# A change to a kernel

A Trainium2 kernel in raw Bass. Each change is traced through the code before it is run; then its result is given, and at the end why.

## The inputs

From the reference program:

~~~python
kernel_name = 'mk_adj_ffn_d2_adj_r2_f5fae4'
~~~

The reference program's inputs, by name, type and shape:

~~~text
x: float32 [1354, 256]
adj: float32 [1354, 1354]
L0_gnn_W: float32 [256]
L0_ffn_ln1_g: float32 [256]
L0_ffn_ln1_b: float32 [256]
L0_ffn_ln2_g: float32 [256]
L0_ffn_ln2_b: float32 [256]
L0_ffn_wq: float32 [256, 256]
L0_ffn_bq: float32 [256]
L0_ffn_wk: float32 [256, 256]
L0_ffn_bk: float32 [256]
L0_ffn_wv: float32 [256, 256]
L0_ffn_bv: float32 [256]
L0_ffn_wo: float32 [256, 256]
L0_ffn_bo: float32 [256]
L0_ffn_router_w: float32 [256, 8]
L0_ffn_router_b: float32 [8]
L0_ffn_w1: float32 [8, 256, 1024]
L0_ffn_b1: float32 [8, 1024]
L0_ffn_w2: float32 [8, 1024, 256]
L0_ffn_b2: float32 [8, 256]
L1_gnn_W: float32 [256, 256]
L1_gnn_attn_l: float32 [256, 1]
L1_gnn_attn_r: float32 [256, 1]
L1_ffn_Wg: float32 [256, 8]
L1_ffn_bg: float32 [8]
L1_ffn_W1: float32 [8, 256, 1024]
L1_ffn_b1: float32 [8, 1024]
L1_ffn_W2: float32 [8, 1024, 256]
L1_ffn_b2: float32 [8, 256]
~~~

## The kernel

This version passes the check below. Parts that the changes do not touch are left out, as marked.

~~~python
from contextlib import ExitStack
import numpy as np
import concourse.bass as bass
from concourse import mybir
F32 = mybir.dt.float32
F32R = mybir.dt.float32r
BF16 = mybir.dt.bfloat16
I32 = mybir.dt.int32
ALU = mybir.AluOpType
ACT = mybir.ActivationFunctionType
AX_X = mybir.AxisListType.X
P = 128
N = 1354
D = 256
DT = D // P
T = -(-N // P)
NP = T * P
LAST = N - (T - 1) * P
H = 8
DK = D // H
QC = 452
QB = 4
# ... lines 23 to 25 left out
NC4 = NP // QB
# ... lines 27 to 56 left out
SCALE = float(1.0 / np.sqrt(np.float32(DK)))
# ... lines 58 to 68 left out
X_PARTS = ((0, 4), (4, 8), (8, T))
C_ID = 0
# ... lines 71 to 103 left out
def build_program(nc, a, out):
    with ExitStack() as ctx:
# ... lines 106 to 116 left out
        x_res = place("x_res", [T, D])
# ... lines 118 to 136 left out
        stats = place("stats", [T, 6])
# ... lines 138 to 185 left out
        v_st = [place(f"v_st{i}", [T, 2 * DK]) for i in range(2)]
# ... lines 187 to 191 left out
        hid_hi = place("hid_hi", [T, D], F32R)
# ... lines 193 to 249 left out
        ident = const[:, C_ID:C_ID + P]
# ... lines 251 to 303 left out
        ps = ctx.enter_context(nc.psum_tensor("ps", [P, 8, 512], F32))
# ... lines 305 to 326 left out
        s_x = [sem(f"x_loaded{n}") for n in range(len(X_PARTS))]
        s_const = sem("const_loaded")
# ... lines 329 to 342 left out
        s_g0_row = sem("graph0_row_done")
        s_x1 = sem("x1_ready")
        s_stat = sem("x1_moments_ready")
# ... lines 346 to 352 left out
        s_qk_out = [sem(f"qk_written{i}") for i in range(3)]
# ... lines 354 to 454 left out
        qk_chunks = [(hi_d, lo_d, mt, c) for mt in range(DT) for hi_d, lo_d in ((q_hi_d, q_lo_d), (k_hi_d, k_lo_d))
                     for c in range(QB)]
        HALF = len(qk_chunks) // 2
        def qk_bank(n):
            return n if n < HALF else 3 + (n - HALF) % 5
        def qk_pieces(n):
            hi_d, lo_d, mt, c = qk_chunks[n]
            if hi_d is q_hi_d or c < QB - 1:
# ... lines 463 to 469 left out
        W1 = slice(0, DT * F)
        W2 = slice(DT * F, B1AT)
# ... lines 472 to 479 left out
        block = ctx.enter_context(nc.Block())
        GROUPS = [range(third * T + sum(PARTS[:n]), third * T + sum(PARTS[:n + 1]))
                  for third in range(H * THIRDS) for n in range(len(PARTS))]
        TURN = [(h + 1) * CHUNKS + h + min(4 if h else 2, (H - 1 - h) * CHUNKS) for h in range(H)]
        SLOTS = H * CHUNKS + H
        def chunk_of(slot):
            return divmod(slot - sum(at < slot for at in TURN), CHUNKS)
        FILL = TURN[0] + 7
        BESIDE = 4
        AHEAD = 14
        def slots_by(phase):
            return min(SLOTS, FILL + -(-SLOTS * (phase + 1) // len(GROUPS)) + min(phase + 1, AHEAD))
        YT_AT = 3
        @block.sync
        def _(sp):
            for n, (lo, hi) in enumerate(X_PARTS):
                sp.dma_start(x_res[:, lo:hi, :], a["x"][lo * P:hi * P, :].rearrange("(t p) d -> p t d", p=P)).then_inc(s_x[n], 16)
            sp.dma_start(const[:, :], a["const"]).then_inc(s_const, 16)
            sp.dma_start(rows[:, :, :].rearrange("p a d -> p (a d)"),
                         a["rows"].partition_broadcast(P)).then_inc(s_const, 16)
            adj = a["adj_t"].rearrange("(t p) n -> t p n", p=P)
            for j in range(3):
                sp.dma_start(adj0[j][:, :], adj[j]).then_inc(s_adj0[j], 16)
            for name, dst in (("vecs", vecs[:, :]), ("w_attn", w_attn[:, :, :, :]), ("w_graph", w_graph[:, :, 0:D]),
                              ("w_graph_t", w_graph_t[:, :, :]), ("attn_lr", attn_lr[:, :, :]),
                              ("w_router", w_router[:, :, :, :]), ("b2_l1", b2_l1[:, :])):
                sp.dma_start(dst, a[name]).then_inc(s_wts, 16)
            sp.dma_start(b1_l1[:, :, :], a["w_l1"][:, :, B1AT:W1COLS]).then_inc(s_wts, 16)
            def load_row(slots, loaded, readers, j, k):
                sp.wait_ge(readers, j - 2)
                sp.dma_start(slots[k][:, :], adj[j]).then_inc(loaded[k], 16)
            for j in range(3, T):
                load_row(adj0, s_adj0, s_alo, j, j % 3)
            sp.wait_ge(s_zero, 1)
            sp.dma_start(x0_d[0:P, :], zeros[:, 0:D]).then_inc(s_zfill, 16)
            sp.dma_start(x1_d[0:P, :], zeros[:, :]).then_inc(s_zfill, 16)
            sp.wait_ge(s_g0_row, ROWS0_DONE)
            for e in range(2):
                sp.dma_start(w_l0[e][:, :], a["w_l0"][e]).then_inc(s_w0[e], 16)
            def store_qk(n):
                hi_d, lo_d, mt, c = qk_chunks[n]
                there = (slice(mt * P, mt * P + P), slice(c * NC4, c * NC4 + NC4))
                sp.wait_ge(s_qk_hi, n + 1)
                sp.dma_start(hi_d[there], proj_hi[n % 3].bitcast(F32)[:, :]).then_inc(s_qk_out[n % 3], 16)
                sp.wait_ge(s_qk_lo, n + 1)
                sp.dma_start(lo_d[there], proj_lo[n % 3].bitcast(F32)[:, :]).then_inc(s_qk_out[n % 3], 16)
# ... lines 526 to 538 stand in the diff
                sp.dma_start(v_st[k][:, :, 0:DK], v_all[:, :, h * DK:(h + 1) * DK]).then_inc(s_v_st[k], 16)
            def load_max(h):
# ... lines 541 to 547 stand in the diff
            load_values(1, 1)
            for n in range(HALF, 2 * HALF):
                store_qk(n)
            load_max(0)
            load_stack(2)
            def store_third(h, third):
                rows_at = slice((h % 4) * DK, (h % 4 + 1) * DK)
                cols = slice(third * QC, (third + 1) * QC)
                n = h * THIRDS + third
                if n == 0:
                    sp.wait_ge(s_pad, 1)
                sp.wait_ge(s_cr, PRIMED + n + 1)
                for b, dst in enumerate((ctx_even, den_even, ctx_odd, den_odd)):
                    sp.dma_start(dst[rows_at, h // 4, cols],
                                 ctx_raw[n % 2][b * DK:(b + 1) * DK, :]).then_inc(s_cout[n % 2], 16)
            for h in range(H):
                if h >= 1:
                    if h + 2 < H:
                        if h + 2 == H // 2:
                            stored(2 * HALF)
                        sp.wait_ge(s_s2, h * UNITS)
                        load_stack(h + 2)
                    store_third(h - 1, 2)
                    if h + 1 < H:
                        load_values((h + 1) % 2, h + 1)
                store_third(h, 0)
                if h + 1 < H:
                    load_max(h + 1)
                if h + 1 < H:
                    store_third(h, 1)
            sp.wait_ge(s_norm_act, normed_act(3))
            sp.dma_start(x0_d[P:P + NP, :].rearrange("(t p) d -> p t d", p=P), nat[:, :, :]).then_inc(s_rows0, 16)
            def experts(i, last):
                for k in range(2):
                    e = i * 2 + k
                    if not last:
                        sp.wait_ge(s_w1lo, e + 1)
                        sp.wait_ge(s_w2lo, e + 1)
                        sp.dma_start(w_l0[k][:, :], a["w_l0"][bass.ds(e + 2, 1), :, :]
                                     .rearrange("a p n -> p (a n)")).then_inc(s_w0[k], 16)
                    sp.wait_ge(s_yo, PRIMED + e + 1)
                    sp.dma_start(ys0_d[bass.ds(e * CAPP, (CT - 1) * P), :].rearrange("(c p) d -> p c d", p=P),
                                 y0[k][:, 0:CT - 1, :]).then_inc(s_ys[k], 16)
                    sp.dma_start(ys0_d[bass.ds(e * CAPP + (CT - 1) * P, CREM), :],
                                 y0[k][0:CREM, CT - 1, :]).then_inc(s_ys[k], 16)
            with sp.Fori(0, E // 2 - 1) as i:
# ... lines 594 to 616 left out
            sp.dma_start(out[0:whole, :].rearrange("(t p) d -> p t d", p=P), x_res[:, 0:T - 1, :]).then_inc(s_sum0, 16)
            sp.dma_start(out[whole:N, :], x_res[0:LAST, T - 1, :]).then_inc(s_sum0, 16)
            sp.wait_ge(s_te, 1)
            sp.wait_ge(s_w1, 32)
            for e in range(RING, E):
                due = sp.value_load(ends_due[0:1, e - RING:e - RING + 1], min_val=PRIMED + 1, max_val=PRIMED + TILES1)
                sp.wait_ge(s_y1_ps, due)
                for c in range(PIECES):
                    cols = slice(c * SLOTCOLS // PIECES, (c + 1) * SLOTCOLS // PIECES)
# ... lines 626 to 629 left out
        def _(pool):
# ... lines 631 to 635 left out
            for k in range(2):
                pool.memset(v_st[k][:, 0:T - 1, DK:2 * DK], 1.0).then_inc(s_vz, 1)
                pool.memset(v_st[k][:, T - 1, DK:2 * DK], 0.0).then_inc(s_vz, 1)
            pool.wait_ge(s_vz, 5)
            for k in range(2):
                pool.memset(v_st[k][0:LAST, T - 1, DK:2 * DK], 1.0).then_inc(s_vz, 1)
            for k in range(3):
                pool.memset(k_st[k].bitcast(F32)[3 * DK:3 * DK + 2, :], 1.0).then_inc(s_kone, 1)
            pool.wait_ge(s_vz, 7)
            pool.wait_ge(s_kone, 3)
            pool.wait_ge(s_const, 32)
            pool.wait_ge(s_wts, WTS)
            pool.tensor_scalar(center[:, 0, :], ident, -1.0 / D, None, ALU.add)
            pool.memset(center[:, 1, :], -1.0 / D)
            pool.memset(head_sums[:, :, 0:P - DK], 0.0)
            for k in range(2):
                pool.tensor_tensor(head_sums[:, k, P - DK:P], ident[:, (1 - k) * DK:(2 - k) * DK],
                                   ident[:, (3 - k) * DK:(4 - k) * DK], ALU.add)
# ... lines 654 to 660 left out
            for n in range(HALF, 2 * HALF):
# ... lines 662 to 680 left out
            for n in range(PARTS1):
# ... lines 682 to 690 left out
                for half in (slice(0, SPLIT // 2), slice(SPLIT // 2, SPLIT)):
# ... lines 692 to 726 left out
                if t >= 3:
                    pool.wait_ge(s_x1_ps, t - 2)
                    pool.wait_ge(s_goal, t - 2)
                pool.indirect_dma_start(
                    out=x1t[t % 3][:, :], out_offset=None, in_=x1_d[:, :],
                    in_offset=bass.IndirectOffsetOnAxis(ap=goal[:, t:t + 1], axis=0),
                    bounds_check=P + NP - 1, oob_is_err=False).then_inc(s_x1l[t % 3], 16)
            pool.wait_ge(s_rows1, 16)
            pool.wait_ge(s_idx, GOALS_READY)
            for t in range(5):
                load_rows1(t)
            pool.wait_ge(s_sum0, 32)
            pool.wait_ge(s_te, 1)
            for t in range(TILES1):
                if t + 5 < TILES1:
                    load_rows1(t + 5)
                pool.wait_ge(s_y1, PRIMED + t + 1)
                if t:
                    pool.wait_ge(s_sum, t * 16)
                pool.indirect_dma_start(
                    out=out[:, :], out_offset=bass.IndirectOffsetOnAxis(ap=out_row[:, t:t + 1], axis=0),
                    in_=y1t[t % 2][:, :], in_offset=None, bounds_check=N - 1, oob_is_err=False,
                    compute_op=ALU.add).then_inc(s_sum, 16)
        @block.scalar
        def _(act):
            def root(k):
                act.wait_ge(s_var, k)
                act.activation(std[:, :], var[:, :], ACT.Sqrt).then_inc(s_std, 1)
            def turned(r, g, b):
                for n in range(3):
                    lo, hi = 4 * n * P, min(4 * n + 4, T) * P
                    act.wait_ge(s_tr, tr_before(r) + 2 * n + 1)
                    if g is None:
                        act.activation(nt[:, 0, lo:hi], ps[:, 2 * n, 0:hi - lo], ACT.Identity).then_inc(s_tr_act, 1)
                    else:
                        act.activation(nt[:, 0, lo:hi], ps[:, 2 * n, 0:hi - lo], ACT.Identity,
                                       bias=vecs[:, b:b + 1], scale=vecs[:, g:g + 1]).then_inc(s_tr_act, 1)
            def normed(k, src, dst):
                act.wait_ge(s_rstd, k)
                for t in range(1, T, 2):
                    act.activation(dst[:, t, :], src[:, t, :], ACT.Identity, bias=shift[:, t:t + 1],
                                   scale=rstd[:, t:t + 1]).then_inc(s_norm_act, 1)
            root(1)
            normed(1, x_res, nat)
            for j in range(T):
                act.wait_ge(s_adj0[j % 3], 16 * (j // 3 + 1))
# ... lines 773 to 778 stand in the diff
            root(3)
            normed(2, x_res, nat)
            act.wait_ge(s_wts, WTS)
            turned(0, V_G1, V_B1)
            def qk_high(n):
                act.wait_ge(s_qk_ps, n + 1)
                if n >= 3:
                    act.wait_ge(s_qk_out[n % 3], 32 * (n // 3))
                for lo, hi, bank in qk_pieces(n):
                    if n >= HALF:
                        act.activation(proj[n % 3][:, lo:hi], ps[:, bank, 0:hi - lo], ACT.Identity, bias=qk_bias(n))
                    last = act.activation(proj_hi[n % 3][:, lo:hi], ps[:, bank, 0:hi - lo], ACT.Identity, bias=qk_bias(n))
                last.then_inc(s_qk_hi, 1)
            for n in range(HALF):
                qk_high(n)
            def exps(g):
                act.wait_ge(s_s2, g + 1)
                if g >= 8:
                    act.wait_ge(s_av, PRIMED + g - 7)
                act.activation(expo[g % 8][:, :], ps[:, 3 + g % 3, 0:QC], ACT.Exp, scale=SCALE).then_inc(s_exp, 1)
            def copy_third(n):
                act.wait_ge(s_av, PRIMED + (n + 1) * T)
                act.wait_ge(s_cout[n % 2], PRIMED + n // 2 * 64)
                act.activation(ctx_raw[n % 2][:, :], ps[:, 6 + n % 2, 0:QC], ACT.Identity).then_inc(s_cr, 1)
            for t in range(T):
                act.activation(u[:, t, :], x_res[:, t, :], ACT.Identity, bias=shift_u[:, t:t + 1],
                               scale=rstd_u[:, t:t + 1]).then_inc(s_u1, 1)
            act.wait_ge(s_ones, 1)
            act.activation(psum_e[:, 0:1], ones[:, 0:1], ACT.Exp).then_inc(s_table, 1)
            for n in range(HALF, 2 * HALF):
                qk_high(n)
            act.wait_ge(s_table, 2)
            for k in range(3):
                act.wait_ge(s_qk_out[k], 32 * len(range(k, 2 * HALF, 3)))
            for j, group in enumerate(GROUPS):
                for g in group:
                    exps(g)
                if j and j % len(PARTS) == 0:
                    copy_third(j // len(PARTS) - 1)
            copy_third(H * THIRDS - 1)
            def weights_high(k, loaded):
                act.wait_ge(s_w0[k], loaded)
                for w in (W1, W2):
                    act.activation(w_hi[k][:, w], w_l0[k][:, w], ACT.Identity).then_inc(s_whi, 1)
            def root_table():
                act.activation(std[:, 0:1], ones[:, 0:1], ACT.Sqrt).then_inc(s_table, 1)
            def raw_copies(r, lo, hi):
                for t in range(lo, hi):
                    act.wait_ge(s_tr, tr_before(r) + t + 1)
                    act.activation(nt[:, :, t * P:(t + 1) * P], ps[:, 4 + t % 2, 0:DT * P].rearrange("p (c n) -> p c n", n=P),
                                   ACT.Identity).then_inc(s_tr_act, 1)
            def normed_all(k, src, dst):
                for t in range(T):
                    act.activation(dst[:, t, :], src[:, t, :], ACT.Identity, bias=shift[:, t:t + 1],
# ... lines 833 to 841 left out
            def rows_out(e, k, written):
                act.wait_ge(s_yo_ps, PRIMED + e + 1)
                act.wait_ge(s_ys[k], PRIMED + written)
                act.activation(y0[k][:, 0:2, :], ps[:, 6, :].rearrange("p (s d) -> p s d", d=D), ACT.Identity)
                act.activation(y0[k][0:CREM, 2, :], ps[0:CREM, 7, 0:D], ACT.Identity).then_inc(s_yo, 1)
            def expert0(i, k, first=False, more=True):
# ... lines 848 to 861 left out
                for c in range(DT):
                    last = act.activation(y0_t[:, c, :], ps[:, 4 + c, 0:CAPP], ACT.Identity, bias=w_l0_b2[k][:, c:c + 1])
# ... lines 864 to 872 left out
            def normed_group(n):
# ... lines 874 to 877 left out
                for t in range(lo + 1, hi, 2):
                    act.activation(nat[:, t, :], x_res[:, t, :], ACT.Identity, bias=shift[:, t:t + 1],
                                   scale=rstd[:, t:t + 1]).then_inc(s_norm_act, 1)
            def turned_group(n):
                lo, hi = ROW_GROUPS[n]
                for c in range(DT):
                    act.wait_ge(s_tr, tr_before(2) + 2 * n + c + 1)
                    act.activation(nt[:, c, lo * P:hi * P], ps[:, TURN_BANKS[n] + c, 0:(hi - lo) * P],
                                   ACT.Identity).then_inc(s_tr_act, 1)
# ... lines 887 to 909 left out
            def positive(j, k):
                act.activation(wgt[k][:, :], pq_rows[:, 0, :], ACT.Identity,
# ... lines 912 to 933 left out
            raw_copies(3, 3, T)
            act.wait_ge(s_table, 4)
            root(8)
            act.wait_ge(s_lg, 2)
            act.activation(probs[:, :, :], lg[:, :, :], ACT.Exp).then_inc(s_pexp, 1)
            normed_all(5, x_res, sent[:, :, 0:D])
            act.wait_ge(s_small, COMB_TURNED)
            for n in range(3):
                lo, hi = 4 * n * P, min(4 * n + 4, T) * P
                last = act.copy(comb_t[:, lo:hi], ps[0:E, n, 0:hi - lo])
            last.then_inc(s_combt, 1)
            act.activation(std[:, 0:1], ones[:, 0:1], ACT.Gelu_apprx_tanh)
            act.wait_ge(s_te, 1)
            def gelu1(t, k, first=False):
                e = act.value_load(tile_expert[0:1, bass.ds(t, 1)], min_val=0, max_val=E - 1)
                act.wait_ge(s_h1t_ps, t + 1)
                if not first:
                    act.wait_ge(s_h1lo, t)
                for f in range(FT):
                    last = act.activation(h1[:, f, :], ps[:, 4 + f // 4, (f % 4) * P:(f % 4 + 1) * P],
                                          ACT.Gelu_apprx_tanh, bias=b1_l1[:, bass.ds(e, 1), f])
                last.then_inc(s_h1f, 1)
                act.wait_ge(s_h1f, t + 1)
                if not first:
                    act.wait_ge(s_y1_ps, PRIMED + t - 1)
                act.activation(h1_hi[k][:, :, :], h1[:, :, :], ACT.Identity).then_inc(s_h1, 1)
            gelu1(0, 0, first=True)
            gelu1(1, 1)
            with act.Fori(1, TILES1 // 2) as i:
                for k in range(2):
                    gelu1(i * 2 + k, k)
            gelu1(TILES1 - 1, 0)
        @block.tensor
        def _(pe):
            def turn(r, k, src=nat):
                for n in range(3):
                    pe.wait_ge(s_norm_dve, normed_dve(k, min(4 * n + 3, T - 1)))
                    pe.wait_ge(s_norm_act, normed_act(k, min(4 * n + 3, T - 1)))
                    for c in range(DT):
                        for t in range(4 * n, min(4 * n + 4, T)):
                            last = pe.transpose(ps[:, 2 * n + c, (t - 4 * n) * P:(t - 4 * n + 1) * P],
                                                src[:, t, c * P:(c + 1) * P], ident)
                        last.then_inc(s_tr, 1)
            def turned(r):
                pe.wait_ge(s_tr_act, tr_act_before(r) + 3)
# ... lines 979 to 990 stand in the diff
                    return pe.matmul(sums0(t), adj_lo[j % 2][:, t * P:(t + 1) * P], hid_hi[:, j, :], start=False,
                                     stop=j == T - 1, skip_group_check=True)
                if j < T - 1:
                    for t in range(T):
                        high(t)
                    pe.wait_ge(s_alo, j + 1)
                    for t in range(T):
                        mm = low(t)
                    mm.then_inc(s_g0_row, 1)
                else:
                    pe.wait_ge(s_alo, j + 1)
                    for t in range(T):
                        high(t)
                        mm = low(t)
                        if t % 2 or t == T - 1:
                            mm.then_inc(s_g0_row, 1)
            pe.wait_ge(s_rparts, 1)
            pe.wait_ge(s_ones, 1)
            for layer, w in enumerate((w_gained[:, :, :], w_router[:, 1, :, :])):
                for c in range(DT):
                    at = (layer * DT + c) * E
                    for kt in range(DT):
                        pe.matmul(ps[:, 7, at:at + E], center[:, 0 if kt == c else 1, :], w[:, kt, :],
                                  start=kt == 0, stop=kt == DT - 1)
            for layer in range(2):
                at = 2 * DT * E + layer * E
                if layer == 0:
                    for kt in range(DT):
                        pe.matmul(ps[:, 7, at:at + E], b2_wide[:, kt, :], w_router[:, 0, kt, :], start=kt == 0, stop=False)
                mm = pe.matmul(ps[:, 7, at:at + E], ones[0:E, :], bias_diag[:, layer, :], start=layer == 1, stop=True)
            mm.then_inc(s_small, 1)
            pe.wait_ge(s_const, 32)
            turn(0, 2)
            turned(0)
            pe.wait_ge(s_wts, WTS)
            pe.wait_ge(s_table, 1)
            def qk_product(n):
                hi_d, lo_d, mt, c = qk_chunks[n]
                w = w_attn[:, 0 if hi_d is q_hi_d else 1, :, :]
                if n >= HALF + 5:
                    pe.wait_ge(s_qk_hi, n - 4)
                for kt in range(DT):
                    mm = pe.matmul(ps[:, qk_bank(n), 0:NC4], w[:, kt, mt * P:(mt + 1) * P],
                                   nt[:, kt, c * NC4:(c + 1) * NC4], start=kt == 0, stop=kt == DT - 1)
                mm.then_inc(s_qk_ps, 1)
            for n in range(HALF):
                qk_product(n)
# ... lines 1038 to 1046 left out
            def fill_slot(i):
                if i >= 3:
                    pe.wait_ge(s_mx, i - 2)
                if i in TURN:
                    pe.wait_ge(s_hl, TURN.index(i) + 1)
                    pe.transpose(ps[0:2 * T, i % 3, 0:P], m_hl.bitcast(F32)[:, :], ident).then_inc(s_s1, 1)
                else:
                    h, n = chunk_of(i)
                    if n == 0:
                        pe.wait_ge(s_stack[h % 3], h // 3 * 96 + 96)
                    pe.matmul(ps[:, i % 3, 0:KC], q_st[h % 3][0:3 * DK, (n // KB) * P:(n // KB + 1) * P],
                              k_st[h % 3][0:3 * DK, (n % KB) * KC:(n % KB + 1) * KC],
                              start=True, stop=True).then_inc(s_s1, 1)
            def scores(g):
                h, m = divmod(g, UNITS)
                third, kt = divmod(m, T)
                if m == 0:
                    pe.wait_ge(s_mload[h % 3], h // 3 * 16 + 16)
                if g >= 3:
                    pe.wait_ge(s_exp, PRIMED + g - 2)
                pe.matmul(ps[:, 3 + g % 3, 0:QC], k_st[h % 3][0:3 * DK + 2, kt * P:(kt + 1) * P],
                          q_st[h % 3][0:3 * DK + 2, third * QC:(third + 1) * QC],
                          start=True, stop=True).then_inc(s_s2, 1)
            def values(g, side, lo, hi):
                h, kt = g // UNITS, g % T
                at = 2 * DK * side
                return pe.matmul(ps[at:at + 2 * DK, 6 + g // T % 2, lo:hi], v_st[h % 2][:, kt, :], expo[g % 8][:, lo:hi],
                                 start=kt < 2, stop=kt == T - 1, skip_group_check=True)
            def group_values(group):
                first = group[0]
                if first % UNITS == 0:
                    pe.wait_ge(s_v_st[first // UNITS % 2], first // UNITS // 2 * 16 + 16)
                if first % T == 0 and first >= 2 * T:
                    pe.wait_ge(s_cr, PRIMED + first // T - 1)
                pe.wait_ge(s_exp, PRIMED + group[-1] + 1)
                for g in group:
                    if g % T == T - 1:
                        values(g, 0, 0, QC // 2)
                        values(g, 1, QC // 2, QC).then_inc(s_av, 1)
                    else:
                        values(g, g % T % 2, 0, QC).then_inc(s_av, 1)
            def last_sums(n):
                pe.wait_ge(s_cr, PRIMED + H * THIRDS - 1 + n)
                if n:
                    pe.wait_ge(s_ctx, 3)
                else:
                    pe.wait_ge(s_mx, SLOTS)
                for k in range(2):
                    mm = pe.matmul(ps[:, LAST_BANKS[n][k], 0:QC], head_sums[:, k, :],
                                   ctx_raw[(H * THIRDS - 2 + n) % 2][:, :], start=True, stop=True)
                mm.then_inc(s_wo, 1)
            pe.wait_ge(s_v, T)
# ... lines 1099 to 1107 stand in the diff
            for g in GROUPS[0]:
                scores(g)
            for j, group in enumerate(GROUPS):
                slots = list(range(slots_by(j - 1) if j else FILL, slots_by(j)))
                for g in GROUPS[j + 1] if j + 1 < len(GROUPS) else ():
                    if slots:
                        fill_slot(slots.pop(0))
                    scores(g)
                for i in slots:
                    fill_slot(i)
                group_values(group)
                if j == len(GROUPS) - len(PARTS):
                    last_sums(0)
            def turn_raw(t, r, src, ready, needed):
                pe.wait_ge(ready, needed)
                if t >= 2:
                    pe.wait_ge(s_tr_act, tr_act_before(r) + t - 1)
                for c in range(DT):
                    mm = pe.transpose(ps[:, 4 + t % 2, c * P:(c + 1) * P], src[:, t, c * P:(c + 1) * P], ident)
                mm.then_inc(s_tr, 1)
            def logits(t, layer, r):
                pe.wait_ge(s_tr_act, tr_act_before(r) + t + 1)
                for kt in range(DT):
                    mm = pe.matmul(ps[:, 6, t * E:(t + 1) * E], nt[:, kt, t * P:(t + 1) * P], router_c[:, layer, kt, :],
                                   start=kt == 0, stop=kt == DT - 1)
                if t == T - 1:
                    mm.then_inc(s_lgt_ps, 1)
            def positions(layer):
                pe.wait_ge(s_mask, 2 * layer + 1)
                pe.matmul(ps[:, 7, 0:T * E], tri_b[:, :], mask_b[:, :, :].rearrange("p t e -> p (t e)"),
                          start=True, stop=False, skip_group_check=True)
                for t in range(T - 1):
                    mm = pe.matmul(ps[:, 7, (t + 1) * E:T * E].rearrange("p (t e) -> p t e", e=E), ones_b[:, :],
                                   mask_b[:, t:t + 1, :].to_broadcast([P, T - 1 - t, E]),
                                   start=False, stop=t == T - 2, skip_group_check=True)
                if layer:
                    for t in range(T):
                        mm = pe.matmul(ps[:, 7, 256:256 + E], ones_b[:, :], mask_b[:, t, :], start=t == 0, stop=t == T - 1,
                                       skip_group_check=True)
                mm.then_inc(s_pos, 1)
            def out_product(t):
                pe.wait_ge(s_ctx, 3 if t == 2 else 2 + min((t * P + P - 1) // QC, THIRDS - 1))
                if t >= 3:
                    pe.wait_ge(s_u2, t - 2)
                for kt in range(DT):
                    mm = pe.matmul(ps[:, OUT_BANKS[t % 3], 0:D], nt[:, kt, t * P:(t + 1) * P], w_attn[:, 3, kt, :],
# ... lines 1154 to 1181 left out
            def exact(out, k, at, hi, lo, first, last):
                w_cols = slice(at, at + P)
# ... lines 1184 to 1186 left out
            def rows_out(e):
                pe.wait_ge(s_yt, PRIMED + e + 1)
                pe.wait_ge(s_yo, PRIMED + e)
                for s in range(CT):
                    w = P if s < CT - 1 else CREM
                    for c in range(DT):
                        mm = pe.transpose(ps[0:w, 6 + s // 2, (s % 2) * D + c * P:(s % 2) * D + (c + 1) * P],
                                          y0_t[:, c, s * P:s * P + w], ident)
# ... lines 1195 to 1231 left out
            def turn_group(n):
# ... lines 1233 to 1237 left out
                for c in range(DT):
                    for t in range(lo, hi):
                        last = pe.transpose(ps[:, TURN_BANKS[n] + c, (t - lo) * P:(t - lo + 1) * P],
                                            nat[:, t, c * P:(c + 1) * P], ident)
# ... lines 1242 to 1280 left out
            def graph1(j, k, first):
                for t in range(GA):
                    mm = pe.matmul(ps[:, t, 0:D + 2], wgt[k][:, t * P:(t + 1) * P],
                                   hg[:, j, :] if first else hg[:, bass.ds(j, 1), :].rearrange("p a d -> p (a d)"),
                                   start=first, stop=False, skip_group_check=True)
# ... lines 1286 to 1303 left out
            for t in range(GA):
                turn_raw(t, 3, x_res, s_xelu, 1)
# ... lines 1306 to 1310 left out
            for t in range(GA, T):
                turn_raw(t, 3, x_res, s_xelu, 2)
# ... lines 1313 to 1317 left out
            for t in range(T):
                mm = pe.transpose(ps[0:E, t // 4, (t % 4) * P:(t % 4 + 1) * P], comb[:, t, :], ident)
# ... lines 1320 to 1328 left out
            for t in range(T):
                if t == PLACES_AT:
                    places()
                pe.matmul(ps[:, B2_BANKS[t], t % 2 * D:(t % 2 + 1) * D], comb_t[:, t * P:(t + 1) * P], b2_l1[:, :],
                          start=t % 2 == 0, stop=t % 2 == 1 or t == T - 1, skip_group_check=True).then_inc(s_b2, 1)
            pe.wait_ge(s_w1, 32)
            pe.wait_ge(s_te, 1)
            def xs1_in(t, k, loaded):
                pe.wait_ge(s_x1l[k], loaded)
                pe.wait_ge(s_x1t, t)
                for c in range(DT):
                    mm = pe.transpose(ps[:, 0, c * P:(c + 1) * P], x1t[k][:, c * P:(c + 1) * P], ident)
# ... lines 1341 to 1356 left out
            def h1_turn(t):
                pe.wait_ge(s_h1pre, t + 1)
                pe.wait_ge(s_h1f, t)
                for f in range(FT):
                    mm = pe.transpose(ps[:, 4 + f // 4, (f % 4) * P:(f % 4 + 1) * P], h1pre[:, f * P:(f + 1) * P], ident)
                mm.then_inc(s_h1t_ps, 1)
            def down1(t, k):
# ... lines 1364 to 1368 left out
                for f in range(FT):
                    at = AT2 + f * 2 * D
                    pe.matmul(ps[:, 6, :], h1_hi[k][:, f, :], part_of(at, 2 * D), start=f == 0, stop=False,
                              skip_group_check=True)
                    mm = pe.matmul(ps[:, 6, 0:D], h1_lo[k][:, f, :], part_of(at, D), start=False, stop=f == FT - 1,
                                   skip_group_check=True)
# ... lines 1375 to 1399 left out
        def _(dve):
# ... lines 1401 to 1412 left out
                return dve.scalar_tensor_tensor(out=out[:, :], in0=mv[:, :, 0], scalar=-1.0, in1=factor[:, :],
                                                op0=ALU.mult, op1=ALU.mult)
            def moments():
                for t in range(T):
                    last = dve.bn_aggr(mv[:, t, :], stats[:, t, :])
                step(last)
            def apply(t, src, dst):
                return dve.tensor_scalar(dst[:, t, :], src[:, t, :], mv[:, t, 0:1], rstd[:, t:t + 1],
                                         ALU.subtract, ALU.mult)
            def normed(src, dst, masked=False):
                moments()
                inverse_root(mv[:, :, 1], rstd)
                minus_mean(rstd, shift).then_inc(s_rstd, 1)
                for t in range(0, T, 2):
                    last = apply(t, src, dst)
                    if masked and t == T - 1:
                        step(last)
                        last = dve.tensor_scalar(dst[:, t, :], dst[:, t, :], valid[:, t:t + 1], None, ALU.mult)
                    last.then_inc(s_norm_dve, 1)
            def turned(r, g, b):
                for n in range(3):
                    lo, hi = 4 * n * P, min(4 * n + 4, T) * P
                    dve.wait_ge(s_tr, tr_before(r) + 2 * n + 2)
                    src = ps[:, 2 * n + 1, 0:hi - lo]
                    if g is None:
                        dve.tensor_copy(nt[:, 1, lo:hi], src).then_inc(s_tr_dve, 1)
                    else:
                        dve.tensor_scalar(nt[:, 1, lo:hi], src, vecs[:, g + 1:g + 2], vecs[:, b + 1:b + 2],
                                          ALU.mult, ALU.add).then_inc(s_tr_dve, 1)
            for n, (lo, hi) in enumerate(X_PARTS):
                dve.wait_ge(s_x[n], 16)
                for t in range(lo, hi):
                    last = dve.bn_stats(stats[:, t, :], x_res[:, t, :])
            step(last)
            normed(x_res, nat)
            dve.wait_ge(s_const, 32)
            for t in range(T):
                dve.wait_ge(s_norm_dve, normed_dve(1, t))
                dve.wait_ge(s_norm_act, normed_act(1, t))
                step(dve.tensor_tensor(nat[:, t, :], nat[:, t, :], rows[:, 2, :], ALU.mult))
                step(dve.tensor_copy(hid_hi[:, t, :], nat[:, t, :]))
                dve.tensor_tensor(hid_lo[:, t, :], nat[:, t, :], hid_hi.bitcast(F32)[:, t, :], ALU.subtract).then_inc(s_hid, 1)
                dve.wait_ge(s_ahi, t + 1)
                dve.tensor_tensor(adj_lo[t % 2][:, :], adj0[t % 3][:, :], adj_hi[t % 2].bitcast(F32)[:, :],
                                  ALU.subtract).then_inc(s_alo, 1)
            dve.tensor_copy(tri_b[:, :], const[:, C_TRI:C_TRI + P])
# ... lines 1459 to 1467 stand in the diff
                        dve.wait_ge(s_stat, b)
                        dve.bn_aggr(mv[:, t, :], stats[:, t, :])
# ... lines 1470 to 1482 stand in the diff
            step(dve.tensor_tensor(rstd[:, :], rstd[:, :], mv[:, :, 1], ALU.mult))
# ... lines 1484 to 1489 stand in the diff
            dve.wait_ge(s_wts, WTS)
            turned(0, V_G1, V_B1)
            def qk_low(n):
                dve.wait_ge(s_qk_hi, n + 1)
                for lo, hi, bank in qk_pieces(n):
                    last = dve.scalar_tensor_tensor(out=proj_lo[n % 3][:, lo:hi], in0=ps[:, bank, 0:hi - lo], scalar=qk_bias(n),
                                                    in1=proj_hi[n % 3].bitcast(F32)[:, lo:hi], op0=ALU.add, op1=ALU.subtract)
                last.then_inc(s_qk_lo, 1)
            for n in range(HALF):
                qk_low(n)
            dve.wait_ge(s_vz, 1)
            for t in range(T):
                w = P if t < T - 1 else LAST
                dve.wait_ge(s_v_ps, t + 1)
                dve.tensor_tensor(v_all[0:w, t, :], ps[0:w, t % 8, 0:D], rows[0:w, 0, :], ALU.add).then_inc(s_v, 1)
            def empty_slot(i):
                dve.wait_ge(s_s1, i + 1)
                if i in TURN:
                    h = TURN.index(i)
                    if h >= 1:
                        dve.wait_ge(s_mload[(h - 1) % 3], (h - 1) // 3 * 16 + 16)
                    dve.tensor_copy(m_rows[:, :], ps[0:2 * T, i % 3, 0:P]).then_inc(s_mx, 1)
                else:
                    h, n = chunk_of(i)
                    dve.tensor_reduce(mx4[:, n // KB, n % KB:n % KB + 1], ps[:, i % 3, 0:KC], AX_X, ALU.max).then_inc(s_mx, 1)
                    if n == CHUNKS - 1:
                        neg_max(h, i)
            def neg_max(h, i):
                dve.wait_ge(s_mx, i + 1)
                dve.tensor_reduce(negm[:, :], mx4[:, :, :], AX_X, ALU.max).then_inc(s_mq, 1)
                dve.wait_ge(s_mq, h * 2 + 1)
                dve.tensor_scalar(m_hl[:, 0:T], negm[:, :], -1.0, None, ALU.mult).then_inc(s_mq, 1)
                dve.wait_ge(s_mq, h * 2 + 2)
                dve.scalar_tensor_tensor(out=m_hl[:, T:2 * T], in0=negm[:, :], scalar=-1.0, in1=m_hl.bitcast(F32)[:, 0:T],
                                         op0=ALU.mult, op1=ALU.subtract).then_inc(s_hl, 1)
            def normalize(c, cols, placed, rows_at=slice(0, P)):
                for n in placed:
                    dve.wait_ge(s_cout[n % 2], PRIMED + 64 * (n // 2 + 1))
                den_at, ctx_at = den_even[rows_at, c, cols], ctx_even[rows_at, c, cols]
                step(dve.tensor_tensor(den_at, den_at, den_odd[rows_at, c, cols], ALU.add))
                dve.tensor_tensor(ctx_at, ctx_at, ctx_odd[rows_at, c, cols], ALU.add)
                step(dve.reciprocal(den_at, den_at))
                return dve.tensor_tensor(ctx_at, ctx_at, den_at, ALU.mult)
            def normalize_last(n):
                den_bank, ctx_bank = LAST_BANKS[n]
                dve.wait_ge(s_wo, LAST_DONE[n])
                rows_at = slice(P - DK, P)
                cols = third[1 + n]
                step(dve.reciprocal(den_even[rows_at, 1, cols], ps[rows_at, den_bank, 0:QC]))
                dve.tensor_tensor(ctx_even[rows_at, 1, cols], ps[rows_at, ctx_bank, 0:QC], den_even[rows_at, 1, cols],
# ... lines 1540 to 1544 left out
            third = [slice(n * QC, (n + 1) * QC) for n in range(THIRDS)]
            final = [(H - 1) * THIRDS + n for n in range(THIRDS)]
            normalize(0, slice(0, COVER), (H // 2 * THIRDS - 2, H // 2 * THIRDS - 1)).then_inc(s_ctx, 1)
            for n in (1, 2):
                step(normalize(1, third[n], (final[n] - THIRDS,), slice(0, P - DK)))
            normalize(1, third[0], (final[0],)).then_inc(s_ctx, 1)
            normalize_last(0)
            def add_out(t):
                dve.wait_ge(s_wo, t + 3 if t else 2)
                dve.tensor_tensor(u[:, t, :], u[:, t, :], ps[:, OUT_BANKS[t % 3], 0:D], ALU.add).then_inc(s_u2, 1)
                if t >= 1:
                    dve.wait_ge(s_u2, t)
                    dve.bn_stats(stats[:, t - 1, :], u[:, t - 1, :])
                if t >= 3:
                    dve.bn_aggr(mv[:, t - 3, :], stats[:, t - 3, :])
# ... lines 1560 to 1564 left out
            step(dve.bn_stats(stats[:, T - 1, :], u[:, T - 1, :]))
            for t in range(T - 3, T - 1):
                dve.bn_aggr(mv[:, t, :], stats[:, t, :])
            step(dve.bn_aggr(mv[:, T - 1, :], stats[:, T - 1, :]))
# ... lines 1569 to 1675 left out
            dve.tensor_tensor(x_res[:, :, :], x_res[:, :, :], u[:, :, :], ALU.add).then_inc(s_x1u, 1)
# ... lines 1677 to 1683 left out
            def normed_group(n):
                lo, hi = ROW_GROUPS[n]
                for t in range(lo, hi):
                    dve.wait_ge(s_gath[t], 16)
                    dve.tensor_tensor(x_res[:, t, :], x_res[:, t, :], nat[:, t, :], ALU.add).then_inc(s_x2, 1)
                    if t > lo:
                        dve.wait_ge(s_x2, t)
                        dve.bn_stats(stats[:, t - 1, :], x_res[:, t - 1, :])
                dve.wait_ge(s_x2, hi)
                step(dve.bn_stats(stats[:, hi - 1, :], x_res[:, hi - 1, :]))
                for t in range(lo, hi):
                    last = dve.bn_aggr(mv[:, t, :], stats[:, t, :])
# ... lines 1696 to 1702 left out
                for t in range(lo, hi, 2):
                    last = apply(t, x_res, nat)
# ... lines 1705 to 1762 left out
            def elu(n, lo, hi):
# ... lines 1764 to 1766 left out
                xf = x_res[:, lo:hi, :].rearrange("p t d -> p (t d)")
# ... lines 1768 to 1772 left out
                for t in range(lo, hi):
                    last = dve.bn_stats(stats[:, t, :], x_res[:, t, :])
                step(last)
                for t in range(lo, hi):
                    last = dve.bn_aggr(mv[:, t, :], stats[:, t, :])
# ... lines 1778 to 1825 left out
            for half in range(2):
                n = slice(half * T, half * T + T)
# ... lines 1828 to 1853 left out
            for t in range(0, T, 2):
                w = min(2, T - t)
                dve.wait_ge(s_b2, t + w)
                dve.tensor_tensor(x_res[:, t:t + w, :], x_res[:, t:t + w, :],
# ... lines 1858 to 1960 left out
~~~

## The check

Each version is built for the chip and then run in the instruction-level simulator with its race detector on. The run must end, and the outputs must be finite and agree with the reference within bounds. A version can fail by a data race, a semaphore race, a deadlock, NaN or inf, wrong values, a read of memory that it has not written, or a refusal by the build. The simulator fills memory that was never written with NaN and refuses most reads of bytes that still belong to an earlier tile.

## Change 1, to the kernel above

~~~diff
--- before.py
+++ after.py
@@ -526,13 +526,12 @@
             def stored(count):
                 for k in range(3):
                     sp.wait_ge(s_qk_out[k], 32 * len(range(k, count, 3)))
-            for n in range(HALF):
-                store_qk(n)
-            stored(HALF)
-            def load_stack(h):
+            def load_queries(h):
                 k, rows_at = h % 3, slice(h * DK, (h + 1) * DK)
                 for b, src in enumerate((q_hi_d, q_hi_d, q_lo_d)):
                     sp.dma_start(q_st[k].bitcast(F32)[b * DK:(b + 1) * DK, :], src[rows_at, :]).then_inc(s_stack[k], 16)
+            def load_keys(h):
+                k, rows_at = h % 3, slice(h * DK, (h + 1) * DK)
                 for b, src in enumerate((k_hi_d, k_lo_d, k_hi_d)):
                     sp.dma_start(k_st[k].bitcast(F32)[b * DK:(b + 1) * DK, :], src[rows_at, :]).then_inc(s_stack[k], 16)
             def load_values(k, h):
@@ -541,7 +540,17 @@
                 sp.wait_ge(s_mx, TURN[h] + 1)
                 sp.dma_start(q_st[h % 3].bitcast(F32)[3 * DK:3 * DK + 2, :].rearrange("c (t p) -> c t p", p=P),
                              m_rows.bitcast(F32)[:, :]).then_inc(s_mload[h % 3], 16)
-            load_stack(0)
+            def load_stack(h):
+                load_queries(h)
+                load_keys(h)
+            for n in range(QB + 2):
+                store_qk(n)
+            sp.wait_ge(s_qk_out[0], 64)
+            load_queries(0)
+            for n in range(QB + 2, HALF):
+                store_qk(n)
+            stored(HALF)
+            load_keys(0)
             load_stack(1)
             sp.wait_ge(s_v, T)
             load_values(0, 0)
@@ -773,6 +782,11 @@
                 if j >= 2:
                     act.wait_ge(s_g0_row, j - 1)
                 act.activation(adj_hi[j % 2][:, :], adj0[j % 3][:, :], ACT.Identity).then_inc(s_ahi, 1)
+            for b in range(6):
+                w = min(2, T - 2 * b)
+                act.wait_ge(s_g0_row, T + b)
+                act.activation(x_res[:, 2 * b:2 * b + w, :], ps[:, b, 0:w * D].rearrange("p (t d) -> p t d", d=D),
+                               ACT.Identity).then_inc(s_x1, 1)
             act.wait_ge(s_small, ROUTER_DONE)
             act.copy(router_all[:, :], ps[:, 7, 0:2 * DT * E + 2 * E]).then_inc(s_table, 1)
             root(2)
@@ -979,12 +993,17 @@
                 pe.wait_ge(s_tr_dve, tr_dve_before(r) + 3)
             def sums0(t):
                 return ps[:, t // 2, (t % 2) * D:(t % 2 + 1) * D]
+            pe.wait_ge(s_const, 32)
+            for n, (lo, hi) in enumerate(X_PARTS):
+                pe.wait_ge(s_x[n], 16)
+                for t in range(lo, hi):
+                    pe.matmul(sums0(t), ident, x_res[:, t, :], start=t % 2 == 0, stop=False, skip_group_check=True)
             for j in range(T):
                 pe.wait_ge(s_hid, j + 1)
                 pe.wait_ge(s_ahi, j + 1)
                 def high(t):
                     rows_at = adj_hi[j % 2][:, t * P:(t + 1) * P]
-                    pe.matmul(sums0(t), rows_at, hid_hi[:, j, :], start=j == 0 and t % 2 == 0, stop=False,
+                    pe.matmul(sums0(t), rows_at, hid_hi[:, j, :], start=False, stop=False,
                               skip_group_check=True)
                     pe.matmul(sums0(t), rows_at, hid_lo[:, j, :], start=False, stop=False, skip_group_check=True)
                 def low(t):
@@ -1099,9 +1118,9 @@
             pe.wait_ge(s_kone, 3)
             pe.wait_ge(s_vz, 7)
             for n in range(HALF, 2 * HALF):
-                qk_product(n)
                 for i in range((n - HALF) * BESIDE, (n - HALF + 1) * BESIDE):
                     fill_slot(i)
+                qk_product(n)
             for i in range(HALF * BESIDE, FILL):
                 fill_slot(i)
             pe.wait_ge(s_qk_hi, 2 * HALF)
@@ -1459,9 +1478,9 @@
             dve.wait_ge(s_ones, 1)
             dve.tensor_copy(ones_b[:, :], ones[:, :])
             def stats_of(b):
-                dve.wait_ge(s_x1, b + 1)
+                dve.wait_ge(s_g0_row, T + b)
                 for t in range(2 * b, min(2 * b + 2, T)):
-                    last = dve.bn_stats(stats[:, t, :], x_res[:, t, :])
+                    last = dve.bn_stats(stats[:, t, :], ps[:, b, t % 2 * D:(t % 2 + 1) * D])
                 last.then_inc(s_stat, 1)
                 for t in range(2 * b - 2, 2 * b):
                     if t >= 0:
@@ -1470,13 +1489,7 @@
                 if b == 5:
                     dve.wait_ge(s_stat, 6)
             for b in range(6):
-                w = min(2, T - 2 * b)
-                dve.wait_ge(s_g0_row, T + b)
-                dve.tensor_tensor(x_res[:, 2 * b:2 * b + w, :], x_res[:, 2 * b:2 * b + w, :],
-                                  ps[:, b, 0:w * D].rearrange("p (t d) -> p t d", d=D), ALU.add).then_inc(s_x1, 1)
-                if b:
-                    stats_of(b - 1)
-            stats_of(5)
+                stats_of(b)
             step(dve.bn_aggr(mv[:, T - 1, :], stats[:, T - 1, :]))
             inverse_root(mv[:, :, 1], rstd_u)
             step(dve.tensor_tensor(rstd[:, :], rstd_u[:, :], rstd_u[:, :], ALU.mult))
@@ -1484,6 +1497,7 @@
             inverse_root(rstd[:, :], shift)
             step(dve.tensor_tensor(rstd[:, :], shift[:, :], rstd_u[:, :], ALU.mult))
             minus_mean(rstd_u, shift_u)
+            dve.wait_ge(s_x1, 6)
             minus_mean(rstd, shift).then_inc(s_rstd, 1)
             for t in range(0, T, 2):
                 apply(t, x_res, nat).then_inc(s_norm_dve, 1)
~~~

### Trace

1. The hunks, in order.
- SP, first two hunks: `load_stack` is split into `load_queries` and `load_keys`. `load_queries(0)` moves ahead of `stored(HALF)`, behind six `store_qk` calls and `sp.wait_ge(s_qk_out[0], 64)`. Touches `q_hi_d`, `q_lo_d`, `q_st[0]`, `s_stack[0]`, `s_qk_out`.
- ACT: six new copies of `ps[:, b, 0:w * D]` into `x_res`, waiting on `s_g0_row` at T + b, incrementing `s_x1`.
- PE: new identity matmuls seed `sums0(t)` (banks 0 to 5) with `x_res`; `high` loses `start`.
- PE: `fill_slot` now comes before `qk_product(n)` in the second half.
- DVE: `stats_of(b)` waits on `s_g0_row` and reads `ps[:, b, ...]`; the residual add is removed.
- DVE: new `wait_ge(s_x1, 6)` before the `s_rstd` increment.

2. Constants. T = 11, DT = 2, QB = 4, sixteen chunks, HALF = 8. Chunks 0 to 3 are q with mt 0, chunks 4 to 7 are k with mt 0. Each `store_qk(n)` issues two DMAs on `s_qk_out[n % 3]`, 32 in all.

3. The early query load. `range(QB + 2)` stores chunks 0 to 5. Semaphore 0 carries chunks 0 and 3, semaphore 1 carries 1 and 4, semaphore 2 carries 2 and 5. Head 0 reads rows 0 to 31 of `q_hi_d` and `q_lo_d` over all columns, so it needs chunks 0, 1, 2 and 3.
- Chunks 0 and 3: `s_qk_out[0] >= 64`. Chunk 6 is not yet issued by SP, so 64 is the full count of both.
- Chunk 1: is it ordered without a wait on semaphore 1? `store_qk(4)` waits `s_qk_hi >= 5`. `qk_high(4)` increments that only after `act.wait_ge(s_qk_out[1], 32 * (4 // 3))`, which is 32. Chunk 4's own stores come later, so 32 is chunk 1 landed.
- Chunk 2: `store_qk(5)` waits `s_qk_hi >= 6`, and `qk_high(5)` waited `s_qk_out[2] >= 32`.
All four chunks have landed before the load is issued, through that chain. Chunks 4 to 7 write the k tensors, which this load does not read.

4. The destination of that load. `q_st[0]` is now written earlier than before. Whether it shares bytes with `proj_hi`, `proj_lo` or another live buffer is decided in the `place` lines, which are left out. The count on `s_stack[0]` is still three plus three DMAs, 96, matching `h // 3 * 96 + 96` in `fill_slot` for h = 0. `load_keys(0)` stays behind `stored(8)`, which waits 96, 96 and 64.

5. The PE seed. Operands: `ident` and `x_res[:, t, :]` come from `place` without the `F32R` argument, both in SBUF, output 256 fp32 columns in one bank. `s_const >= 32` covers the two DMAs on that semaphore, and `s_x[n] >= 16` covers each part. Bits: t = 0 has `start` and clears bank 0, writing columns 0 to 255; t = 1 finds clear bits at 256 to 511 and overwrites. t = 10 starts bank 5 alone. The Trainium skill, in PSUM — Partial Sum Buffer, allows this form: the first flag only on the first matmul in the bank, with disjoint columns. Every later `high` and `low` adds, so the sum is x plus the graph product, the value the removed DVE add formed.

6. ACT overwrites `x_res` after earlier readers? PE's seed reads precede the matmuls that increment `s_g0_row`, and matmuls complete in program order. DVE's first `bn_stats` and `apply` reads lie before `s_hid`, which PE waits on for each j up to 11. ACT's own `normed(1, x_res, nat)` is awaited by DVE through `s_norm_act` before `s_hid`. The waits at T + b lie behind all three.

7. Counting `s_g0_row`. Rows j = 0 to 9 give 10. The last row increments at t = 1, 3, 5, 7, 9, 10, giving 11 to 16. So T + b = 11 + b marks bank b complete: 11 for bank 0, 14 for bank 3, 16 for bank 5. PE then moves on to bank b + 1, so neither new reader meets a PE write in its own bank.

8. The two readers of bank b. ACT: `act.wait_ge(s_g0_row, T + b)` then reads `ps[:, b, 0:w * D]` on all 128 partitions. DVE: `dve.wait_ge(s_g0_row, T + b)` then `bn_stats` reads `ps[:, b, t % 2 * D:...]` on all 128 partitions. Is anything placed between them?
- ACT increments `s_x1`; DVE's only remaining wait on it is `wait_ge(s_x1, 6)`, after all six `stats_of` calls. The old `wait_ge(s_x1, b + 1)` inside `stats_of` is gone.
- DVE increments `s_stat`; the printed waits on it are DVE's own. ACT's next waits are `s_small` and `s_var`, after its six copies.
- For b = 0: ACT has finished `adj_hi` for j = 10, DVE has finished `adj_lo` for t = 10 and two small copies. Both are released by the same increment to 11 and start on bank 0 together. The same holds at 14 for bank 3 and 16 for bank 5.
The PSUM page of the Trainium skill states that any two different engines on one bank and quadrant collide, ScalarE read against VectorE read included, whether the columns are the same or not, and that colliding readers mostly get wrong data. Six pairs of ACT and DVE accesses to one bank carry no order.

9. Later uses of `x_res` and the banks. DVE's `apply(t, x_res, nat)` follows `wait_ge(s_x1, 6)`. ACT's `normed(2, x_res, nat)` waits `s_rstd >= 2`, whose increment is behind that same wait, so ACT's read follows its own completed writes. PE's `turn(0, 2)` overwrites banks 0 to 5 after `s_norm_dve` and `s_norm_act` for the second norm, both downstream of `s_x1` at 6 and `s_stat` at 6. Waiting cycle? ACT's copies need only PE's `s_g0_row`, and `root(2)` follows them, so DVE's `inverse_root` is served. The `router_all` copy reads bank 7 only.

10. The swap in the second half. `fill_slot(0)` waits `s_stack[0] >= 96` and writes banks 0 to 2, now before `qk_product(8)` on bank 3. The stack load needs chunks 0 to 7 only, so no cycle arises there. `pe.wait_ge(s_v, T)` stands before the loop and frees the banks DVE read for `v_all`. `fill_slot(i)` for i >= 3 waits `s_mx >= i - 2`: trip n = 8 needs `empty_slot(0)`. How DVE and Pool interleave `empty_slot` with the second-half low parts is in lines left out; the printed `empty_slot(0)` needs only `s_s1 >= 1`. Bank reuse at n = 13 keeps `s_qk_hi >= 9`.

11. Weighing. The query load is closed by the chain through `s_qk_hi`, the seed by its flags, the `x_res` write by `s_g0_row`. The unordered pair of step 8 is present on every schedule, since no semaphore links the two engines in that stretch, and it is met at the end of the first graph sum, before the attention phase where the unseen lines of steps 4 and 10 matter. The forecast is a PSUM bank conflict between ACT's copy and DVE's `bn_stats` on bank 0, reported as a data race.

Verdict before the run: it fails with a data race (chance of passing: 15 in 100).

### Result

The version failed with a data race.

~~~text
PsumBankConflict: PSUM bank conflict (core 0): Activation READ(ps) and the earlier DVE READ(ps) both use PSUM bank 0, partitions 0-31, and nothing orders them: the earlier instruction is DVE instruction #79 and engine Activation is only synchronized with DVE instructions through #75.
Prior Instruction I-8855 : DVE BNStats out=[dt.float32@stats_65_set+6:[[66, 128], [1, 6]]] in=[dt.float32@ps_set+256:[[4096, 128], [1, 256]]]  update:S[x1_moments_ready]++1
Current Instruction I-1582 : ACT Activation wait:S[graph0_row_done]>=11 out=[dt.float32@x_res_49_set:[[2816, 128], [1, 512]]] in=[dt.float32@ps_set:[[4096, 128], [1, 512]], 0, 1, 0] func=ActivationFunctionType.Identity  update:S[x1_ready]++1
~~~

## Trying a fix

Step 8 found it: on bank 0, ACT's copy I-1582, waiting only for graph0_row_done at 11, meets DVE's bn_stats I-8855 unordered. A repair that keeps both engines' PSUM reads must order the pair in every bank. Restoring `wait_ge(s_x1, b + 1)` does so for all six and keeps both PSUM reads.

~~~diff
--- before.py
+++ after.py
@@ -1479,5 +1479,5 @@
             dve.tensor_copy(ones_b[:, :], ones[:, :])
             def stats_of(b):
-                dve.wait_ge(s_g0_row, T + b)
+                dve.wait_ge(s_x1, b + 1)
                 for t in range(2 * b, min(2 * b + 2, T)):
                     last = dve.bn_stats(stats[:, t, :], ps[:, b, t % 2 * D:(t % 2 + 1) * D])
~~~

ACT's increment to b + 1 follows its read of bank b, and ACT had waited for PE's sums there, so DVE follows both, while ACT moves to later banks. ACT needs only `s_g0_row` for these copies, so no cycle arises. What remains is what the first fault could hide: the early write to `q_st[0]`, placed in lines left out, and the moved `fill_slot` against unseen lines of DVE. Passing is more likely than not. Chance of passing: 77 in 100.

The patched version passed the check.

The run confirms that `dve.wait_ge(s_x1, b + 1)` closes the conflict in the simulator; the patched version was not run on a chip. It cures the fault and adds no order beyond what the pair needs. It gives up the overlap of ACT's copy and DVE's `bn_stats` within a bank. Ordering ACT behind DVE's `s_stat` increment for the bank would be another place. The early query load and the `fill_slot` swap were not tested alone.

## Why change 1 failed

The rule that decides the case comes from the Trainium skill, PSUM — Partial Sum Buffer: two engines may not access one bank and quadrant at once, reads against reads included. In the original kernel DVE's add was the only reader of these sums, and `bn_stats` read `x_res` in SBUF.

A run of the failing version on a chip could be harmed: by that page, overlapping reads raise `PSUM_COLLISION` with status 1004 and mostly return wrong data. The overlap on a chip is not run.

The trace in hindsight. The forecast was right. Step 8 decided it, with the count of step 7. One detail of step 10 is false: `fill_slot(0)` writes bank 0 alone, by `i % 3`, and slots 0 to 2 together take banks 0 to 2.

Several steps rested on left-out lines: steps 6 and 9 (`normed_act`, `normed_dve`, `inverse_root`), step 4 (placement of `q_st[0]`), step 10 (interleaving of `empty_slot` with the low parts), and step 5, whose claim that `ident` comes "from `place` without the `F32R` argument" needs the unprinted allocation of `const`. "Start on bank 0 together" in step 8, and that DVE's two small copies are finished by then, were guesses at timing; the message shows DVE first, unordered.

The trace named no second fault. The patched version differs from the failing one in one wait, so those doubts close for the simulator's check; on a chip they are not run.

To carry over. When a change gives one bank and quadrant of PSUM an access from a second engine, a read included, check that a chain of waits puts one access behind the completion of the other. Both waiting on the matmul's semaphore orders each behind PE and leaves them free to collide.
